# A change to a kernel

A Trainium2 kernel in raw Bass. Each change is traced through the code before it is run; then its result is given, and at the end why.

## The inputs

From the reference program:

~~~python
kernel_name = 'mk_decoder_preln_d1_seqx_r4_a85ea0'
~~~

The reference program's inputs, by name, type and shape:

~~~text
x: float32 [16, 128, 256]
ctx_1024: float32 [16, 128, 256]
L0_attn_Wq: float32 [256, 1024]
L0_attn_Wk: float32 [256, 1024]
L0_attn_Wv: float32 [256, 1024]
L0_attn_Wr: float32 [1024, 256]
L0_xattn_w_q: float32 [256, 1024]
L0_xattn_w_k: float32 [256, 1024]
L0_xattn_w_v: float32 [256, 1024]
L0_xattn_w_o: float32 [1024, 256]
L0_ffn_w_in: float32 [1024, 256]
L0_ffn_w_out: float32 [256, 512]
L0_ffn_w1: float32 [1024, 256]
L0_ffn_w2: float32 [8, 256, 512]
L0_ffn_wg: float32 [2, 256]
L0_ffn_we: float32 [8, 256]
L0_ffn_gb: float32 [2]
L0_ffn_eb: float32 [8]
~~~

## The kernel

This version passes the check below. Parts that the changes do not touch are left out, as marked.

~~~python
from contextlib import ExitStack
import concourse.bass as bass
from concourse import mybir
F32 = mybir.dt.float32
F32R = mybir.dt.float32r
ACT = mybir.ActivationFunctionType
ALU = mybir.AluOpType
AX = mybir.AxisListType
P = 128
B, S, D = 16, 128, 256
HEADS, HD = 16, 64
INNER = HEADS * HD
# ... lines 13 to 15 left out
NG = GROUPS + NE
# ... lines 17 to 21 left out
TPG = 4
GT = TPG * P
NGRP = B // TPG
KT = D // P
PAIRS = HEADS // 2
# ... lines 27 to 36 left out
BUFS = 3
HSLOTS = 12
def build(nc, x, ctxT, wq, wk, wv, wr, xq, xk, xv, xr, w1, win, wout, w2, wgate, bgate, out):
    ctx = ExitStack()
    with ctx:
# ... lines 42 to 49 left out
        ident = sb("ident", [P, P])
# ... lines 51 to 60 left out
        psS, psW, psT, psA = ps("psS"), ps("psW"), ps("psT"), ps("psA")
# ... lines 62 to 72 left out
        zT_mm, z_hi, z_lo = sem("zT_mm"), sem("z_hi"), sem("z_lo")
        qk_mm, q_copied, k_copied = sem("qk_mm"), sem("q_copied"), sem("k_copied")
        v_mm, v_copied = sem("v_mm"), sem("v_copied")
        s_seen = sem("s_seen")
        s_mm, min_done, exp_done, recip_done, prob_done = (
            sem("s_mm"), sem("min_done"), sem("exp_done"), sem("recip_done"), sem("prob_done"))
        pT_mm, pT0_copied, pT1_copied = sem("pT_mm"), sem("pT0_copied"), sem("pT1_copied")
        oT_mm, oT_hi, oT_lo = sem("oT_mm"), sem("oT_hi"), sem("oT_lo")
        proj_mm, res_done = sem("proj_mm"), sem("res_done")
        gate_mm, gate_biased, gate_T, gate_copied, gate_step, gate_exp = (
# ... lines 83 to 100 left out
        def flat(ap):
            return ap.rearrange("p a b -> p (a b)")
# ... lines 103 to 106 left out
        def product(o, lhs, rhs, start, stop, **kw):
            (lh, ll), (rh, rl) = lhs, rhs
            nc.tensor.matmul(o, lh, rl, start=start, stop=False, **kw)
            nc.tensor.matmul(o, lh, rh, start=False, stop=False, **kw)
            return nc.tensor.matmul(o, ll, rh, start=False, stop=stop, **kw)
        def ln_stats(dve, g, row_g, loaded=()):
            for t in range(TPG):
                if loaded:
                    dve.wait_ge(loaded[t], 16)
                nc.vector.bn_stats(bnst[:, t, :], row_tile(row_g, t)).then_inc(bn_done, 1)
            dve.wait_ge(bn_done, (g + 1) * TPG)
            dve.sem_inc(bn_seen, 1)
            for t in range(TPG):
                nc.vector.bn_aggr(mv[:, t, :], bnst[:, t, :]).then_inc(mv_done, 1)
        def ln_rows(dve, g, row_g):
            dve.wait_ge(rstd_done, g + 1)
            if not (isinstance(g, int) and g == 0):
                dve.wait_ge(zT_mm, g * KT)
            for t in range(TPG):
                nc.vector.tensor_scalar(z[:, t, :], row_tile(row_g, t), mv[:, t, 0:1], rstd[:, t:t + 1],
                                        ALU.subtract, ALU.mult).then_inc(z_done, 1)
# ... lines 128 to 132 left out
        def ln_rows_pool(pool, g, row_g, tiles):
            if 0 in tiles:
                pool.wait_ge(rstd_done, g + 1)
                pool.wait_ge(zT_mm, g * KT)
                pool.sem_inc(rstd_seen, 1)
            for t in tiles:
                nc.gpsimd.tensor_tensor(z[:, t, :], row_tile(row_g, t), mv[:, t, 0:1].broadcast_to([P, D]),
                                        ALU.subtract).then_inc(z_centred, 1)
            pool.wait_ge(z_centred, g * TPG + tiles[-1] + 1 - TPG)
# ... lines 142 to 163 stand in the diff
            for i in range(2):
                half = flat(xres[:, bass.ds((G - sub * NGRP) * TPG + 2 * i, 2), :])
                r = nc.vector.tensor_tensor(half, psA[:, i, :], half, ALU.add)
            r.then_inc(res_done, 1)
        L0 = 2 * NGRP
        ORDER = (1, 2, 0, 3)
        def gate_logits(pe, n, z_g, bank):
            pe.wait_ge(z_lo, (n + L0 + 1) * KT)
            for k in range(KT):
                mm = product(psW[0:NG, bank, :], (gws[0][:, k, :], gws[1][:, k, :]), (z_g[0][:, k, :], z_g[1][:, k, :]),
                             k == 0, k == KT - 1)
            mm.then_inc(gate_mm, 1)
        def gate_bias(act, n, dst, bank):
            act.wait_ge(gate_mm, n + 1)
            nc.scalar.activation(dst[0:NG, :], psW[0:NG, bank, :], ACT.Identity, bias=gbias[:, 0:1]).then_inc(gate_biased, 1)
        def gate_transposes(pe, n, src):
            pe.wait_ge(gate_biased, n + 1)
            for t in range(TPG):
                c = (ORDER[n] * TPG + t) * NG
                tr = nc.tensor.transpose(psW[:, 1, c:c + NG], src[0:NG, t * P:(t + 1) * P], ident[0:NG, 0:NG])
            tr.then_inc(gate_T, 1)
# ... lines 185 to 188 left out
        w1s = [sb(f"w1_{n}", [P, KT, 2 * HID], F32R) for n in ("hi", "lo")]
        graw = sb("graw", [P, KT, NG])
        gbias = sb("gbias", [NG, 1])
        gws = [sb(f"gw_{n}", [P, KT, NG], F32R) for n in ("hi", "lo")]
# ... lines 193 to 200 left out
        def wait_lo(eng, name):
            before = PIECES[:PIECES.index(name) + 1]
            by_pool = sum(n in BY_POOL for n in before)
            if name in BY_POOL:
                eng.wait_ge(w_lo_pool, by_pool)
            else:
                eng.wait_ge(w_lo, len(before) - by_pool)
# ... lines 208 to 216 left out
        def weights_lo(dve, n, dst, hi, scale=1.0):
            dve.wait_ge(w_hi, n + 1)
            nc.vector.scalar_tensor_tensor(dst, piece(n, dst.shape), scale, hi.bitcast(F32),
                                           ALU.mult, ALU.subtract).then_inc(w_lo, 1)
        def weights_lo_pool(pool, n, dst, hi):
            pool.wait_ge(w_hi, n + 1)
            nc.gpsimd.tensor_tensor(dst, piece(n, dst.shape), hi.bitcast(F32), ALU.subtract).then_inc(w_lo_pool, 1)
# ... lines 224 to 226 left out
        z_of = {1: z1, 2: z2, 0: (zhi, zlo)}
# ... lines 228 to 232 left out
        before = sb("before", [P, P], F32R)
# ... lines 234 to 244 left out
        with att:
            def ab(name, shape, dt=F32):
                return sb(name, shape, dt, att)
# ... lines 248 to 251 left out
            craw = stage[:, 2, CHUNK // 2:].rearrange("p (k t) -> p k t", k=KT)
            chi = ab("chi", [P, KT, GT], F32R)
            clo = ab("clo", [P, KT, GT], F32R)
            q = ab("q", [P, GT])
# ... lines 256 to 266 stand in the diff
            def columns(w, src, c, scale):
                return (k_rows(src)[:, :, c], wh[w][:, :, c], wl[w][:, :, c], scale)
# ... lines 269 to 278 left out
            pieces += [(k_rows(w1)[:, :, c], w1s[0][:, :, c], w1s[1][:, :, c], 1.0) for c in (lower, upper)]
            pieces += [(k_rows(win), wq_hi[:], wq_lo[:], 1.0)]
            late_sources = [k_rows(wout)]
            SWAPS = {(0, 0): ("wq upper", "wr lower"), (0, 1): ("wk upper",), (0, 2): ("wr upper",),
                     (NGRP - 1, 3): ("xq lower",), (NGRP - 1, 4): ("xk lower",), (NGRP - 1, 5): ("xv lower",),
                     (NGRP - 1, 7): ("xv upper",), (NGRP, 0): ("xr lower", "xq upper"), (NGRP, 1): ("xk upper",),
                     (NGRP, 2): ("xr upper",), (2 * NGRP - 1, 3): ("w1 lower",), (2 * NGRP - 1, 5): ("w1 upper",)}
            assert len(pieces) == PIECES.index("wout")
# ... lines 287 to 292 stand in the diff
            def swaps(G, j):
                return [(PIECES.index(n), n in BY_POOL) for n in SWAPS.get((G, j), ())] if isinstance(G, int) else []
            block = att.enter_context(nc.Block())
            @block.sync
            def _(sp):
# ... lines 298 to 312 left out
                sp.dma_start(hs.rearrange("(t p) d -> p t d", p=P),
                             above[:].unsqueeze(1).broadcast_to([P, NT, HID])).then_inc(slots_zero, 16)
# ... lines 315 to 327 left out
            def _(pool):
                nc.gpsimd.memset(ident[:], 0.0).then_inc(zeroed, 1)
# ... lines 330 to 339 left out
                def step(G, j, after):
                    s = G * PAIRS + j
# ... lines 342 to 349 stand in the diff
                        nc.gpsimd.tensor_tensor(flat(clo[:]), flat(craw), flat(chi[:]).bitcast(F32),
                                                ALU.subtract).then_inc(c_lo, 1)
                    if j == LN_AT:
# ... lines 353 to 359 stand in the diff
                        ln_rows_pool(pool, G + 1, G + 1 - after * NGRP, range(t, t + 2))
                    for n, by_pool in swaps(G, j):
                        _, hi, lo, _ = pieces[n]
                        if by_pool:
                            weights_lo_pool(pool, n, lo, hi)
# ... lines 365 to 398 left out
            def _(act):
# ... lines 400 to 403 left out
                def split_context(cg):
                    act.wait_ge(ctx_in, (cg + 1) * 16)
                    nc.scalar.activation(flat(chi[:]), flat(craw), ACT.Copy).then_inc(c_hi, 1)
                def q_copy(G, j):
                    act.wait_ge(qk_mm, 2 * (G * PAIRS + j) + 1)
                    nc.scalar.activation(q[:], psW[:, Q, :], ACT.Copy).then_inc(q_copied, 1)
                def v_copy(G, half, t, bank):
# ... lines 411 to 453 stand in the diff
                        _, hi, _, scale = pieces[n]
                        weights_hi(act, n, hi, scale)
                    if isinstance(G, int) and (G, j) == GATE_AT:
                        act.wait_ge(gate_in, 32)
                        nc.scalar.activation(gws[0][:], graw[:], ACT.Copy).then_inc(g_hi, 1)
# ... lines 459 to 472 stand in the diff
                    for j in range(PEEL, PAIRS):
                        step(G, j, 0)
# ... lines 475 to 480 left out
                with act.Fori(NGRP, 2 * NGRP - 1) as G:
                    for j in range(PEEL, PAIRS):
                        step(G, j, 1)
                    for j in range(PEEL):
                        step(G + 1, j, 1)
# ... lines 486 to 515 stand in the diff
                            dve.sem_inc(s_seen, 1)
                            for n in range(TPG):
                                sc = psS[:, i, n * P:(n + 1) * P]
                                m = nc.vector.tensor_tensor_reduce(sc, sc, mask[:], 1.0, LARGE, ALU.add, ALU.min,
                                                                   nmin[:, i * TPG + n:i * TPG + n + 1])
                        else:
# ... lines 522 to 534 stand in the diff
                        ln_stats(dve, G + 1, row_g)
# ... lines 536 to 557 stand in the diff
                            weights_lo(dve, n, lo, hi, scale)
                    if isinstance(G, int) and (G, j) == GATE_AT:
                        dve.wait_ge(g_hi, 1)
                        nc.vector.tensor_tensor(gws[1][:], graw[:], gws[0][:].bitcast(F32),
                                                ALU.subtract).then_inc(g_lo, 1)
                def first_lo(n):
                    weights_lo(dve, n, pieces[n][2], pieces[n][1], pieces[n][3])
                dve.sem_inc(res_done, 1)
# ... lines 566 to 575 stand in the diff
                for g in range(1, NGRP):
                    dve.wait_ge(x_in[g - 1], 16)
# ... lines 578 to 586 left out
                with dve.Fori(NGRP, 2 * NGRP - 1) as G:
                    for j in range(PEEL, PAIRS):
                        step(G, j, 1, causal=False)
                    for j in range(PEEL):
# ... lines 591 to 606 stand in the diff
                        g = G + j // PAIRS
# ... lines 608 to 628 stand in the diff
                    c = slice(half * HC, (half + 1) * HC)
                    r = slice(t * P, (t + 1) * P)
                    for k in range(KT):
# ... lines 632 to 645 stand in the diff
                    if not first:
                        pe.wait_ge(exp_done, 2 * s)
                    for b in range(TPG):
                        c = slice(b * P, (b + 1) * P)
                        for h, r in enumerate(head_rows):
                            mm = nc.tensor.matmul(psS[:, h, c], q[r, c], kt[r, c], start=True, stop=True,
# ... lines 652 to 734 stand in the diff
                    for j in range(PEEL, PAIRS):
                        step(0, G, j, 0)
# ... lines 737 to 742 left out
                with pe.Fori(NGRP, 2 * NGRP - 1) as G:
                    for j in range(PEEL, PAIRS):
                        step(1, G, j, 1)
                    for j in range(PEEL):
# ... lines 747 to 769 stand in the diff
            def fb(name, shape, dt=F32):
                return sb(name, shape, dt, ffn)
            wouts = hi_lo("wout", [P, HT, D], ffn)
# ... lines 773 to 775 left out
            zs = [z_of[0], z_of[1], z_of[2], z3]
# ... lines 777 to 819 left out
            Y_BANKS = [psT[:, 0, 0:D], psT[:, 1, 0:D], psW[:, 1, 0:D]]
# ... lines 821 to 833 left out
            ROUND = (range(0, 3 * TPG), range(3 * TPG, B))
# ... lines 835 to 885 left out
            def _(act):
# ... lines 887 to 894 left out
                def split(name):
# ... lines 896 to 899 left out
                    nc.scalar.activation(hids[0][:, m, :], silu[:, u % 2, :], ACT.Copy).then_inc(h_hi, 1)
                def w2_hi_part(i):
                    k, c = W2_PARTS[i]
                    act.wait_ge(w2_in[k], 16)
                    nc.scalar.activation(w2s[0][:, k, c], w2s[1][:, k, c].bitcast(F32), ACT.Copy).then_inc(w2_hi, 1)
                def exps(r):
                    tiles = slice(ROUND[r][0], ROUND[r][-1] + 1)
                    act.wait_ge(gate_step, r * GSTEPS + 4)
                    nc.scalar.activation(flat(probs[:, tiles, :]), flat(logits[:, tiles, :]), ACT.Exp).then_inc(gate_exp, 1)
                    act.preload_act_table(ACT.Silu)
# ... lines 910 to 916 stand in the diff
                unit(3)
                unit(4)
                act.preload_act_table(ACT.Exp)
# ... lines 920 to 936 left out
                def expert_hi(i):
# ... lines 938 to 940 left out
                    nc.scalar.activation(flat(hT(0, i)), T_BANKS[i % BUFS], ACT.Copy).then_inc(hT_hi, 1)
                def copy_rows(i):
# ... lines 943 to 945 left out
                    nc.scalar.activation(y_rows(i), Y_BANKS[i % BUFS], ACT.Copy).then_inc(y_copied, 1)
# ... lines 947 to 958 left out
            def _(dve):
# ... lines 960 to 969 left out
                def of_round(r):
                    tiles = slice(ROUND[r][0], ROUND[r][-1] + 1)
                    by_group = [t[:, tiles, GROUPS:NG].rearrange("p t (g e) -> p t g e", g=GROUPS) for t in (logits, probs)]
                    return tiles, logits[:, tiles, 0:GROUPS], by_group[0], probs[:, tiles, 0:GROUPS], by_group[1]
                def gate_maxima(r):
                    tiles, lg, le, _, _ = of_round(r)
# ... lines 976 to 981 left out
                def gate_ranks(r, between=None):
                    tiles, _, _, pg, pe4 = of_round(r)
# ... lines 984 to 1031 left out
                def logits_copy(r):
                    dve.wait_ge(gate_T, (NGRP - 1, NGRP)[r])
                    first, behind = ROUND[r][0], ROUND[r][-1] + 1
                    nc.vector.tensor_copy(flat(logits[:, first:behind, :]),
                                          psW[:, 1, first * NG:behind * NG]).then_inc(gate_copied, 1)
                def unit(u):
                    name = UNITS[u]
                    dve.wait_ge(silu_done, u + 1)
                    if name[0] == "H":
                        T = int(name[1:])
# ... lines 1042 to 1049 left out
                def split(name):
# ... lines 1051 to 1105 left out
                def add_shared(g):
# ... lines 1107 to 1110 left out
                    for i in range(2):
                        half = flat(xres[:, g * TPG + 2 * i:g * TPG + 2 * i + 2, :])
                        nc.vector.tensor_tensor(half, psA[:, i, :], half, ALU.add).then_inc(shared_added, 1)
                def add_routed(i):
                    T = OUT_ORDER[i]
# ... lines 1116 to 1125 left out
                dve.wait_ge(res_done, L0 + 1)
                ln_stats(dve, 3 + L0, 3)
                unit(0)
                logits_copy(0)
# ... lines 1130 to 1136 stand in the diff
                gate_ranks(0, between=3)
                logits_copy(1)
# ... lines 1139 to 1164 left out
                for i in range(NT):
                    dve.wait_ge(hT_hi, i + 1)
                    nc.vector.tensor_tensor(flat(hT(1, i)), T_BANKS[i % BUFS], flat(hT(0, i)).bitcast(F32),
                                            ALU.subtract).then_inc(hT_lo, 1)
# ... lines 1169 to 1186 left out
            def _(pe):
                def unit(name):
# ... lines 1189 to 1195 stand in the diff
                        pe.wait_ge(y_copied, NT)
                    if name[0] == "H":
                        T = int(name[1:])
                        for half in range(2):
                            for k in range(KT):
                                mm = token_half(pair, zs[T // TPG], T % TPG, half, k)
                    else:
# ... lines 1203 to 1205 left out
                        for half in range(2):
                            c = slice(half * HID + m * P, half * HID + (m + 1) * P)
                            for k in range(KT):
                                mm = product(pair[:, half, :], (wins[0][:, k, c], wins[1][:, k, c]),
                                             (zs[g][0][:, k, :], zs[g][1][:, k, :]), k == 0, k == KT - 1)
                    mm.then_inc(ab_mm, 1)
                def shared_out(g):
# ... lines 1213 to 1216 left out
                    else:
                        pe.wait_ge(res_done, L0 + 1)
                    for k in range(HT):
                        pe.wait_ge(h_lo, n * HT + k + 1)
                        for t in range(TPG):
                            r = slice(t * P, (t + 1) * P)
                            mm = product(psA[:, t // 2, (t % 2) * D:(t % 2 + 1) * D], (hids[0][:, k, r], hids[1][:, k, r]),
                                         (wouts[0][:, k, :], wouts[1][:, k, :]), k == 0 and t % 2 == 0, k == HT - 1,
                                         skip_group_check=True)
                    mm.then_inc(shared_mm, 1)
                def slot_counts():
# ... lines 1228 to 1230 left out
                    for t in range(B):
                        mm = nc.tensor.matmul(slots_ps[:, t + 1:B + 1, :], ones[:],
                                              sel[:, t, :].unsqueeze(1).broadcast_to([P, B - t, NE]), start=False,
                                              stop=t == B - 1, skip_group_check=True)
                    mm.then_inc(slot_mm, 1)
# ... lines 1236 to 1242 stand in the diff
                gate_transposes(pe, 3, logitsT)
                unit("H9")
# ... lines 1245 to 1262 left out
                def offset_of(i):
                    return pe.value_load(offsets[0:1, i:i + 1], min_val=0, max_val=(NE - 1) * D)
                def expert(i, offset):
                    pe.wait_ge(hT_lo, i + 1)
                    if i >= BUFS:
                        pe.wait_ge(y_copied, i - BUFS + 1)
                    for k in range(HT):
                        mm = product(Y_BANKS[i % BUFS], (hT(0, i)[:, k, :], hT(1, i)[:, k, :]),
                                     tuple(w[:, k, bass.ds(offset, D)] for w in w2s), k == 0, k == HT - 1)
                    mm.then_inc(y_mm, 1)
                pe.wait_ge(h_done, BEHIND)
                pe.wait_ge(experts_known, 1)
                pe.wait_ge(w2_lo, len(W2_PARTS))
# ... lines 1276 to 1285 stand in the diff
                        shared_out(0)
                    if name == "S20":
# ... lines 1288 to 1316 left out
~~~

## The check

Each version is built for the chip and then run in the instruction-level simulator with its race detector on. The run must end, and the outputs must be finite and agree with the reference within bounds. A version can fail by a data race, a semaphore race, a deadlock, NaN or inf, wrong values, a read of memory that it has not written, or a refusal by the build. The simulator fills memory that was never written with NaN and refuses most reads of bytes that still belong to an earlier tile.

## Change 1, to the kernel above

~~~diff
--- before.py
+++ after.py
@@ -142,22 +142,26 @@
             for t in tiles:
                 nc.gpsimd.tensor_tensor(z[:, t, :], z[:, t, :], rstd[:, t:t + 1].broadcast_to([P, D]),
                                         ALU.mult).then_inc(z_done, 1)
-        def z_transposes(pe, g, banks):
+        Z_MIXED = ((1, psT[:, 0, :]), (0, psW[:, 0, :]))
+        Z_FIRST = ((1, psW[:, 0, :]), (0, psT[:, 0, :]))
+        Z_IN_T = ((1, psT[:, 0, :]), (0, psT[:, 1, :]))
+        Z_IN_W = ((1, psW[:, 0, :]), (0, psW[:, 1, :]))
+        def z_transposes(pe, g, halves):
             pe.wait_ge(z_done, (g + 1) * TPG)
-            for k in range(KT):
+            for k, bank in halves:
                 for t in range(TPG):
-                    mm = nc.tensor.transpose(banks[:, k, t * P:(t + 1) * P], z[:, t, k * P:(k + 1) * P], ident[:])
+                    mm = nc.tensor.transpose(bank[:, t * P:(t + 1) * P], z[:, t, k * P:(k + 1) * P], ident[:])
                 mm.then_inc(zT_mm, 1)
-        def z_split_hi(act, g, banks, hi=None):
+        def z_split_hi(act, g, halves, hi=None):
             hi = zhi if hi is None else hi
-            for k in range(KT):
-                act.wait_ge(zT_mm, g * KT + k + 1)
-                nc.scalar.activation(hi[:, k, :], banks[:, k, :], ACT.Copy).then_inc(z_hi, 1)
-        def z_split_lo(dve, g, banks, split=None):
+            for n, (k, bank) in enumerate(halves):
+                act.wait_ge(zT_mm, g * KT + n + 1)
+                nc.scalar.activation(hi[:, k, :], bank, ACT.Copy).then_inc(z_hi, 1)
+        def z_split_lo(dve, g, halves, split=None):
             hi, lo = split or (zhi, zlo)
-            for k in range(KT):
-                dve.wait_ge(z_hi, g * KT + k + 1)
-                nc.vector.tensor_tensor(lo[:, k, :], banks[:, k, :], hi[:, k, :].bitcast(F32),
+            for n, (k, bank) in enumerate(halves):
+                dve.wait_ge(z_hi, g * KT + n + 1)
+                nc.vector.tensor_tensor(lo[:, k, :], bank, hi[:, k, :].bitcast(F32),
                                         ALU.subtract).then_inc(z_lo, 1)
         def residual(dve, G, sub):
             dve.wait_ge(proj_mm, (G + 1) * PAIRS)
@@ -256,11 +260,11 @@
             kt = ab("kt", [P, GT])
             v = ab("v", [P, TPG, INNER])
             nmin = ab("nmin", [P, TPG * 2])
-            prob = ab("prob", [P, TPG * 2, P])
+            prob = [ab(f"prob{n}", [P, TPG * 2, P]) for n in range(2)]
             psums = ab("psums", [P, TPG * 2])
-            rsum = ab("rsum", [P, TPG * 2])
+            rsum = [ab(f"rsum{n}", [P, TPG * 2]) for n in range(2)]
             pT = ab("pT", [P, 2, GT])
-            oT = [ab(f"oT_{n}", [P, 2, TPG, P], F32R) for n in ("hi", "lo")]
+            oT = [ab(f"oT_{n}", [P, TPG, P], F32R) for n in ("hi", "lo")]
             Q, K, V = 0, 1, 2
             HC, HP = INNER // 2, PAIRS // 2
             lower, upper = slice(0, HC), slice(HC, INNER)
@@ -287,6 +291,8 @@
             STEPS = 2 * NGRP * PAIRS
             PEEL = 3
             LN_AT = PEEL
+            V_AT = 2
+            ZT_AT = PAIRS - 2
             GATE_AT = (2 * NGRP - 1, 4)
             N_CONST = 4
             head_rows = [slice(h * HD, (h + 1) * HD) for h in range(2)]
@@ -342,8 +348,8 @@
                     for i in range(2):
                         pool.wait_ge(recip_done, 2 * s + i + 1)
                         r = slice(i * TPG, (i + 1) * TPG)
-                        nc.gpsimd.tensor_tensor(prob[:, r, :], prob[:, r, :],
-                                                rsum[:, r].unsqueeze(2).broadcast_to([P, TPG, P]),
+                        nc.gpsimd.tensor_tensor(prob[j % 2][:, r, :], prob[j % 2][:, r, :],
+                                                rsum[j % 2][:, r].unsqueeze(2).broadcast_to([P, TPG, P]),
                                                 ALU.mult).then_inc(prob_done, 1)
                     if j == PAIRS - 2 and after == 1:
                         pool.wait_ge(c_hi, G + 2 - NGRP)
@@ -353,7 +359,7 @@
                         ln_scale(pool, G + 1)
                     if after == 2 and j == LN_AT + 1:
                         ln_scale(pool, L0 + 1)
-                    if after == 2 and j == PAIRS - 2:
+                    if after == 2 and j == PAIRS - 1:
                         ln_scale(pool, L0 + 2)
                     if after < 2 and j in (LN_AT + 1, LN_AT + 2):
                         t = (j - LN_AT - 1) * 2
@@ -411,43 +417,45 @@
                     act.wait_ge(v_mm, G * 2 * TPG + half * TPG + t + 1)
                     nc.scalar.activation(v[:, t, half * HC:(half + 1) * HC], psW[:, bank, :], ACT.Copy).then_inc(v_copied, 1)
                 def pT_copy(s):
-                    act.wait_ge(pT_mm, 2 * s - 1)
+                    act.wait_ge(pT_mm, 2 * s + 1)
                     nc.scalar.activation(pT[:, 0, :], psT[:, 0, :], ACT.Copy).then_inc(pT0_copied, 1)
-                def oT_split(s, parity):
-                    act.wait_ge(oT_mm, s)
-                    nc.scalar.activation(flat(oT[0][:, parity, :, :]), psT[:, 1, :], ACT.Copy).then_inc(oT_hi, 1)
-                def step(G, j, after, depth=2):
+                def oT_split(s):
+                    act.wait_ge(oT_mm, s + 1)
+                    nc.scalar.activation(flat(oT[0][:]), psW[:, 1, :], ACT.Copy).then_inc(oT_hi, 1)
+                def step(G, j, after, depth=3):
                     s = G * PAIRS + j
+                    if depth > 2:
+                        oT_split(s - 3)
                     if depth > 1:
-                        oT_split(s - 1, j % 2)
-                    if depth > 0:
-                        pT_copy(s)
+                        pT_copy(s - 2)
                     for i in range(2):
                         act.wait_ge(min_done, 2 * s + i + 1)
-                        if depth > 0:
-                            act.wait_ge(pT_mm, 2 * s + i - 1)
+                        if i == 0 and depth > 1:
+                            act.wait_ge(pT_mm, 2 * (s - 1))
                         for n in range(i * TPG, (i + 1) * TPG):
-                            e = nc.scalar.activation(prob[:, n, :], flat(psS[:])[:, n * P:(n + 1) * P], ACT.Exp,
+                            e = nc.scalar.activation(prob[j % 2][:, n, :], flat(psS[:])[:, n * P:(n + 1) * P], ACT.Exp,
                                                      bias=nmin[:, n:n + 1], scale=-1.0, accum_out=psums[:, n:n + 1])
                         e.then_inc(exp_done, 1)
                         if i == 0 and (j + 1 < PAIRS or after < 2):
                             q_copy(G, j + 1)
                         elif i == 0:
                             gate_bias(act, 0, q, 0)
-                            gate_bias(act, 1, kt, 1)
                     if j == PAIRS - 2 and after == 1:
                         act.wait_ge(qk_mm, 2 * (s + 2))
                         split_context(G + 1 - NGRP)
-                    if 1 <= j <= TPG:
-                        v_copy(G, 1, j - 1, 0)
-                    if after < 2 and j == PAIRS - 2:
-                        z_split_hi(act, G + 1, psW)
-                    if after == 2 and j >= PAIRS - 3:
-                        n = j - (PAIRS - 3)
-                        z_split_hi(act, L0 + n, psW, z_of[ORDER[n]][0])
+                    if depth < 2:
+                        for t in (2 * j, 2 * j + 1):
+                            v_copy(0, 0, t, (t + 1) % 2)
+                    if V_AT <= j < V_AT + TPG:
+                        v_copy(G, 1, j - V_AT, 0)
+                    if after < 2 and j == ZT_AT:
+                        z_split_hi(act, G + 1, Z_MIXED)
+                    if after == 2 and j >= ZT_AT:
+                        n = j - ZT_AT
+                        z_split_hi(act, L0 + n, (Z_MIXED, Z_IN_T)[n], z_of[ORDER[n]][0])
                     if j == PAIRS - 1 and after < 2:
                         for t in range(TPG):
-                            v_copy(G + 1, 0, t, t % 2)
+                            v_copy(G + 1, 0, t, (t + 1) % 2)
                     for n, _ in swaps(G, j):
                         if n == N_ATT - 1:
                             act.wait_ge(proj_mm, NGRP * PAIRS)
@@ -459,14 +467,11 @@
                 def first_hi(n):
                     weights_hi(act, n, pieces[n][1], pieces[n][3])
                 first_hi(Q)
-                z_split_hi(act, 0, psW)
+                z_split_hi(act, 0, Z_FIRST)
                 first_hi(K)
+                q_copy(0, 0)
                 first_hi(V)
-                q_copy(0, 0)
-                for t in range(TPG):
-                    v_copy(0, 0, t, t % 2)
-                    if t == 0:
-                        first_hi(3)
+                first_hi(3)
                 for j in range(PEEL):
                     step(0, j, 0, depth=j)
                 with act.Fori(0, NGRP - 1) as G:
@@ -486,30 +491,34 @@
                 for j in range(PEEL, PAIRS):
                     step(2 * NGRP - 1, j, 2)
                 act.preload_act_table(ACT.Silu)
-                oT_split(STEPS - 1, 0)
-                pT_copy(STEPS)
+                oT_split(STEPS - 3)
+                pT_copy(STEPS - 2)
+                gate_bias(act, 1, kt, 0)
+                oT_split(STEPS - 2)
+                pT_copy(STEPS - 1)
                 act.wait_ge(qk_mm, 2 * STEPS)
                 weights_hi(act, N_ATT + 2, wq_hi[:])
+                oT_split(STEPS - 1)
+                z_split_hi(act, L0 + 2, Z_IN_T, z_of[ORDER[2]][0])
                 gate_bias(act, 2, logitsT, 0)
-                oT_split(STEPS, 1)
             @block.vector
             def _(dve):
                 def k_copy(G, j):
                     dve.wait_ge(qk_mm, 2 * (G * PAIRS + j) + 2)
                     nc.vector.tensor_copy(kt[:], psW[:, K, :]).then_inc(k_copied, 1)
                 def pT_copy(s):
-                    dve.wait_ge(pT_mm, 2 * s)
+                    dve.wait_ge(pT_mm, 2 * s + 2)
                     nc.vector.tensor_copy(pT[:, 1, :], psT[:, 1, :]).then_inc(pT1_copied, 1)
-                def oT_split(s, parity):
-                    dve.wait_ge(oT_hi, s)
-                    nc.vector.tensor_tensor(flat(oT[1][:, parity, :, :]), psT[:, 1, :],
-                                            flat(oT[0][:, parity, :, :]).bitcast(F32), ALU.subtract).then_inc(oT_lo, 1)
-                def step(G, j, after, causal=True, depth=2, sub=0):
+                def oT_split(s):
+                    dve.wait_ge(oT_hi, s + 1)
+                    nc.vector.tensor_tensor(flat(oT[1][:]), psW[:, 1, :], flat(oT[0][:]).bitcast(F32),
+                                            ALU.subtract).then_inc(oT_lo, 1)
+                def step(G, j, after, causal=True, depth=3, sub=0):
                     s = G * PAIRS + j
                     row_g = G + 1 - after * NGRP
+                    if depth > 2:
+                        oT_split(s - 3)
                     for i in range(2):
-                        if i and depth > 1:
-                            oT_split(s - 1, j % 2)
                         dve.wait_ge(s_mm, 2 * s + i + 1)
                         r = slice(i * TPG, (i + 1) * TPG)
                         if causal:
@@ -522,13 +531,14 @@
                             m = nc.vector.tensor_reduce(nmin[:, r], psS[:, i, :].rearrange("p (n k) -> p n k", k=P),
                                                         AX.X, ALU.min)
                         m.then_inc(min_done, 1)
-                    if after == 2 and j >= LN_AT:
-                        n = {LN_AT: 0, LN_AT + 1: 1, PAIRS - 2: 2, PAIRS - 1: 3}.get(j, 0)
-                        if j > LN_AT and n:
-                            ln_rows(dve, L0 + n - 1, ORDER[n - 1])
+                    if depth > 1:
+                        pT_copy(s - 2)
+                    if after == 2:
+                        if j == LN_AT + 1:
+                            ln_rows(dve, L0, ORDER[0])
                         if j == LN_AT:
-                            dve.wait_ge(res_done, NGRP + ORDER[n] + 2)
-                            ln_stats(dve, L0 + n, ORDER[n])
+                            dve.wait_ge(res_done, NGRP + ORDER[0] + 2)
+                            ln_stats(dve, L0, ORDER[0])
                     elif j == LN_AT:
                         if after:
                             dve.wait_ge(res_done, (G + 2 - NGRP if isinstance(G, int) else NGRP) + 1)
@@ -536,22 +546,23 @@
                     for i in range(2):
                         dve.wait_ge(exp_done, 2 * s + i + 1)
                         r = slice(i * TPG, (i + 1) * TPG)
-                        nc.vector.reciprocal(rsum[:, r], psums[:, r]).then_inc(recip_done, 1)
+                        nc.vector.reciprocal(rsum[j % 2][:, r], psums[:, r]).then_inc(recip_done, 1)
                         if i == 0 and (j + 1 < PAIRS or after < 2):
                             k_copy(G, j + 1)
-                        if i == 0 and depth > 0:
-                            pT_copy(s)
-                    if after == 2 and j in (LN_AT + 1, PAIRS - 2):
-                        n = 1 if j == LN_AT + 1 else 2
-                        dve.wait_ge(res_done, NGRP + ORDER[n] + 2)
-                        ln_stats(dve, L0 + n, ORDER[n])
-                    if j == 1 and not (isinstance(G, int) and G == 0):
+                    if after == 2 and j == LN_AT + 1:
+                        dve.wait_ge(res_done, NGRP + ORDER[1] + 2)
+                        ln_stats(dve, L0 + 1, ORDER[1])
+                    if j == 2 and not (isinstance(G, int) and G == 0):
                         residual(dve, G - 1, sub)
-                    if after < 2 and j == PAIRS - 2:
-                        z_split_lo(dve, G + 1, psW)
-                    if after == 2 and j >= PAIRS - 3:
-                        n = j - (PAIRS - 3)
-                        z_split_lo(dve, L0 + n, psW, z_of[ORDER[n]])
+                    if after < 2 and j == ZT_AT:
+                        z_split_lo(dve, G + 1, Z_MIXED)
+                    if after == 2 and j >= ZT_AT:
+                        n = j - ZT_AT
+                        z_split_lo(dve, L0 + n, (Z_MIXED, Z_IN_T)[n], z_of[ORDER[n]])
+                        ln_rows(dve, L0 + n + 1, ORDER[n + 1])
+                        if n == 0:
+                            dve.wait_ge(res_done, NGRP + ORDER[2] + 2)
+                            ln_stats(dve, L0 + 2, ORDER[2])
                     for n, by_pool in swaps(G, j):
                         _, hi, lo, scale = pieces[n]
                         if not by_pool:
@@ -566,10 +577,10 @@
                 ln_stats(dve, 0, 0, x_first)
                 ln_rows(dve, 0, 0)
                 first_lo(Q)
-                z_split_lo(dve, 0, psW)
+                z_split_lo(dve, 0, Z_FIRST)
                 first_lo(K)
+                k_copy(0, 0)
                 first_lo(V)
-                k_copy(0, 0)
                 first_lo(3)
                 for j in range(PEEL):
                     step(0, j, 0, depth=j)
@@ -591,16 +602,19 @@
                         step(G + 1, j, 1, causal=False, sub=1)
                 for j in range(PEEL, PAIRS):
                     step(2 * NGRP - 1, j, 2, causal=False)
-                oT_split(STEPS - 1, 0)
-                pT_copy(STEPS)
+                oT_split(STEPS - 3)
+                pT_copy(STEPS - 2)
+                oT_split(STEPS - 2)
+                pT_copy(STEPS - 1)
                 weights_lo(dve, N_ATT + 2, wq_lo[:], wq_hi[:])
-                oT_split(STEPS, 1)
+                oT_split(STEPS - 1)
+                z_split_lo(dve, L0 + 2, Z_IN_T, z_of[ORDER[2]])
             @block.tensor
             def _(pe):
                 pe.wait_ge(consts, N_CONST)
                 for _ in range(WARM):
                     nc.tensor.matmul(psA[:, 0, 0:P], ident[:], ident[:], start=True, stop=True)
-                def qk_project(sub, G, j):
+                def qk_project(sub, G, j, v_behind=None, evacuated=None):
                     jj = j % PAIRS
                     sources = [(zhi, zlo), (chi, clo) if sub == 1 else (zhi, zlo)]
                     if jj == 0:
@@ -608,21 +622,21 @@
                     half = "lower" if jj < HP else "upper"
                     if jj % HP == 0:
                         wait_lo(pe, f"{'wx'[sub]}q {half}")
-                    if j == 1:
-                        pe.wait_ge(v_copied, G * 2 * TPG + TPG)
-                    elif 3 <= j <= TPG + 2:
-                        pe.wait_ge(v_copied, G * 2 * TPG + TPG + j - 2)
+                    if v_behind is not None:
+                        pe.wait_ge(v_copied, v_behind)
                     for n, (hi, lo) in enumerate(sources):
                         if n == K and jj % HP == 0:
                             wait_lo(pe, f"{'wx'[sub]}k {half}")
                             if sub == 1 and jj == 0:
                                 pe.wait_ge(c_lo, g + 1 - NGRP)
-                        for k in range(KT):
+                        if n == K and evacuated is not None:
+                            pe.wait_ge(oT_lo, evacuated)
+                        for i, k in enumerate((1, 0)):
                             if n == Q and jj == 0:
-                                pe.wait_ge(z_lo, g * KT + k + 1)
+                                pe.wait_ge(z_lo, g * KT + (KT if evacuated is not None else i + 1))
                             c = slice(jj * P, (jj + 1) * P)
                             mm = product(psW[:, n, :], (wh[n][:, k, c], wl[n][:, k, c]), (hi[:, k, :], lo[:, k, :]),
-                                         k == 0, k == KT - 1)
+                                         i == 0, i == KT - 1)
                         mm.then_inc(qk_mm, 1)
                 def v_project(sub, half, t, bank):
                     hi, lo = (chi, clo) if sub == 1 else (zhi, zlo)
@@ -632,14 +646,14 @@
                         mm = product(psW[:, bank, :], (hi[:, k, r], lo[:, k, r]), (wh[V][:, k, c], wl[V][:, k, c]),
                                      k == 0, k == KT - 1)
                     mm.then_inc(v_mm, 1)
-                def v_first_half(sub, G):
+                def v_first_half(sub, G, s, tiles=range(TPG)):
                     wait_lo(pe, f"{'wx'[sub]}v lower")
-                    for t in range(TPG):
-                        if t < 2:
-                            pe.wait_ge((q_copied, k_copied)[t], G * PAIRS + 1)
+                    for n, t in enumerate(tiles):
+                        if n < 2:
+                            pe.wait_ge((k_copied, q_copied)[n], s + 2)
                         else:
                             pe.wait_ge(v_copied, G * 2 * TPG + t - 1)
-                        v_project(sub, 0, t, t % 2)
+                        v_project(sub, 0, t, (t + 1) % 2)
                 def scores(s, first=False):
                     pe.wait_ge(q_copied, s + 1)
                     pe.wait_ge(k_copied, s + 1)
@@ -652,83 +666,87 @@
                                                   skip_group_check=True)
                             if b == TPG - 1:
                                 mm.then_inc(s_mm, 1)
-                def p_transposes(s, i, first=False):
-                    pe.wait_ge(prob_done, 2 * s + i - 1)
-                    if not first and i == 1:
-                        pe.wait_ge(oT_lo, s - 1)
-                    for n in range(TPG):
-                        mm = nc.tensor.transpose(psT[:, i, n * P:(n + 1) * P], prob[:, i * TPG + n, :], ident[:])
-                    mm.then_inc(pT_mm, 1)
+                def p_transposes(s, j):
+                    for i in range(2):
+                        for n in range(TPG):
+                            mm = nc.tensor.transpose(psT[:, i, n * P:(n + 1) * P], prob[j % 2][:, i * TPG + n, :], ident[:])
+                        mm.then_inc(pT_mm, 1)
                 def weighted_values(s, j):
-                    pe.wait_ge(pT0_copied, s)
-                    pe.wait_ge(pT1_copied, s)
+                    pe.wait_ge(pT0_copied, s + 1)
+                    pe.wait_ge(pT1_copied, s + 1)
                     for b in range(TPG):
                         keys = slice(b * P, (b + 1) * P)
                         for h, r in enumerate(head_rows):
                             c = slice(j * P + h * HD, j * P + (h + 1) * HD)
-                            mm = nc.tensor.matmul(psT[r, 1, keys], v[:, b, c], pT[:, h, keys], start=True, stop=True,
-                                                  skip_group_check=True)
+                            mm = nc.tensor.matmul(psW[r, 1, keys], v[:, b, c], pT[:, h, keys],
+                                                  start=True, stop=True, skip_group_check=True)
                     mm.then_inc(oT_mm, 1)
-                def out_project(j, parity):
+                def out_project(j):
                     for t in range(TPG):
-                        mm = product(psA[:, t // 2, (t % 2) * D:(t % 2 + 1) * D], tuple(o[:, parity, t, :] for o in oT),
+                        mm = product(psA[:, t // 2, (t % 2) * D:(t % 2 + 1) * D], tuple(o[:, t, :] for o in oT),
                                      (wo_hi[:, j, :], wo_lo[:, j, :]), j == 0 and t % 2 == 0, j == PAIRS - 1,
                                      skip_group_check=True)
                     mm.then_inc(proj_mm, 1)
-                def step(sub, G, j, after, depth=2):
+                def step(sub, G, j, after, depth=3):
                     s = G * PAIRS + j
+                    if depth > 1:
+                        pe.wait_ge(prob_done, 2 * (s - 1))
+                        if j == PAIRS - 1:
+                            pe.wait_ge(z_lo, (L0 if after == 2 else G + 1) * KT + 1)
                     scores(s, first=depth == 0)
-                    if depth > 0:
-                        p_transposes(s, 0)
-                    if j + 1 < PAIRS:
-                        if after == 2 and j == PAIRS - 2:
-                            pe.wait_ge(z_lo, (L0 + 1) * KT)
-                        qk_project(sub, G, j + 1)
-                    elif after < 2:
-                        qk_project(after, G, j + 1)
+                    if depth > 1:
+                        p_transposes(s - 2, j)
+                    evacuated = s - 2 if depth > 2 else None
+                    if j + 1 < PAIRS or after < 2:
+                        v_behind = None
+                        if depth == 1:
+                            v_behind = 2
+                        elif j == 0 and depth or depth == 2:
+                            v_behind = G * 2 * TPG + TPG
+                        elif V_AT < j <= V_AT + TPG:
+                            v_behind = G * 2 * TPG + TPG + j - V_AT
+                        qk_project(sub if j + 1 < PAIRS else after, G, j + 1, v_behind, evacuated)
                     else:
                         pe.wait_ge(gate_in, 32)
                         pe.wait_ge(g_lo, 1)
-                        pe.wait_ge(z_lo, (L0 + 2) * KT)
-                        for n in range(2):
-                            gate_logits(pe, n, z_of[ORDER[n]], n)
-                    if depth > 0:
-                        p_transposes(s, 1, first=depth == 1)
+                        gate_logits(pe, 0, z_of[ORDER[0]], 0)
+                    if j == ZT_AT:
+                        pe.wait_ge(q_copied, s + 2)
+                        pe.wait_ge(pT0_copied, s - 1)
+                        z_transposes(pe, L0 if after == 2 else G + 1, Z_MIXED)
+                    elif after == 2 and j == PAIRS - 1:
+                        pe.wait_ge(pT0_copied, s - 1)
+                        pe.wait_ge(pT1_copied, s - 1)
+                        z_transposes(pe, L0 + 1, Z_IN_T)
+                    if depth > 2:
+                        if j == 3:
+                            pe.wait_ge(res_done, G + 1)
+                            wait_lo(pe, f"{'wx'[sub]}r lower")
+                        if j == HP + 3:
+                            wait_lo(pe, f"{'wx'[sub]}r upper")
+                        pe.wait_ge(oT_lo, s - 2)
+                        out_project((j - 3) % PAIRS)
+                    if depth < 2:
+                        v_first_half(0, 0, s, (2 * j, 2 * j + 1))
+                    if V_AT <= j < V_AT + TPG:
+                        pe.wait_ge(q_copied, s + 2)
+                        if j == V_AT:
+                            wait_lo(pe, f"{'wx'[sub]}v upper")
+                        v_project(sub, 1, j - V_AT, 0)
+                    if j == PAIRS - 1 and after < 2:
+                        v_first_half(after, G + 1, s)
                     if depth > 1:
                         if j == 2:
-                            pe.wait_ge(res_done, G + 1)
-                            wait_lo(pe, f"{'wx'[sub]}r lower")
+                            pe.wait_ge(v_copied, G * 2 * TPG + TPG)
                         if j == HP + 2:
-                            wait_lo(pe, f"{'wx'[sub]}r upper")
-                        if after < 2 or j < PAIRS - 1:
-                            out_project((j - 2) % PAIRS, j % 2)
-                    if 1 <= j <= TPG:
-                        pe.wait_ge(q_copied, s + 2)
-                        if j == 1:
-                            wait_lo(pe, f"{'wx'[sub]}v upper")
-                        v_project(sub, 1, j - 1, 0)
-                    if j == PAIRS - 2 or after == 2 and j == PAIRS - 3:
-                        pe.wait_ge(q_copied, s + 2)
-                        pe.wait_ge(k_copied, s + 2)
-                    if after < 2 and j == PAIRS - 2:
-                        z_transposes(pe, G + 1, psW)
-                    if after == 2 and j >= PAIRS - 3:
-                        if j == PAIRS - 1:
-                            pe.wait_ge(gate_biased, 2)
-                        z_transposes(pe, L0 + j - (PAIRS - 3), psW)
-                    if j == PAIRS - 1 and after < 2:
-                        v_first_half(after, G + 1)
-                    if depth > 0:
-                        if j == 1:
-                            pe.wait_ge(v_copied, G * 2 * TPG + TPG)
-                        if j == HP + 1:
                             pe.wait_ge(v_copied, G * 2 * TPG + 2 * TPG)
-                        weighted_values(s, (j - 1) % PAIRS)
-                    if after == 2 and j == PAIRS - 1:
-                        out_project(j - 2, j % 2)
-                z_transposes(pe, 0, psW)
+                        if j + 1 < PAIRS:
+                            pe.wait_ge(k_copied, s + 2)
+                        elif after < 2:
+                            pe.wait_ge(v_copied, (G + 1) * 2 * TPG + TPG - 1)
+                        weighted_values(s - 2, (j - 2) % PAIRS)
+                z_transposes(pe, 0, Z_FIRST)
                 qk_project(0, 0, 0)
-                v_first_half(0, 0)
                 for j in range(PEEL):
                     step(0, 0, j, 0, depth=j)
                 with pe.Fori(0, NGRP - 1) as G:
@@ -747,23 +765,34 @@
                         step(1, G + 1, j, 1)
                 for j in range(PEEL, PAIRS):
                     step(1, 2 * NGRP - 1, j, 2)
-                p_transposes(STEPS, 0)
-                p_transposes(STEPS, 1)
-                out_project(PAIRS - 2, 0)
-                gate_logits(pe, 2, z_of[ORDER[2]], 0)
-                gate_transposes(pe, 0, q)
-                gate_transposes(pe, 1, kt)
+                pe.wait_ge(z_lo, (L0 + 2) * KT)
+                pe.wait_ge(prob_done, 2 * (STEPS - 1))
+                p_transposes(STEPS - 2, 0)
+                pe.wait_ge(gate_biased, 1)
+                gate_logits(pe, 1, z_of[ORDER[1]], 0)
+                pe.wait_ge(oT_lo, STEPS - 2)
+                out_project(PAIRS - 3)
+                weighted_values(STEPS - 2, PAIRS - 2)
+                pe.wait_ge(prob_done, 2 * STEPS)
+                p_transposes(STEPS - 1, 1)
                 wait_lo(pe, "w1 lower")
                 wait_lo(pe, "w1 upper")
                 pe.wait_ge(exp_done, 2 * STEPS)
                 for k in range(KT):
                     token_half(psS, z_of[ORDER[0]], 0, 0, k)
-                weighted_values(STEPS, PAIRS - 1)
+                pe.wait_ge(oT_lo, STEPS - 1)
+                out_project(PAIRS - 2)
+                weighted_values(STEPS - 1, PAIRS - 1)
+                z_transposes(pe, L0 + 2, Z_IN_T)
                 for k in range(KT):
                     mm = token_half(psS, z_of[ORDER[0]], 0, 1, k)
                 mm.then_inc(ab_mm, 1)
                 pe.wait_ge(oT_lo, STEPS)
-                out_project(PAIRS - 1, 1)
+                out_project(PAIRS - 1)
+                pe.wait_ge(gate_biased, 2)
+                gate_logits(pe, 2, z_of[ORDER[2]], 0)
+                gate_transposes(pe, 0, q)
+                gate_transposes(pe, 1, kt)
                 gate_transposes(pe, 2, logitsT)
         ffn = ExitStack()
         with ffn:
@@ -910,7 +939,7 @@
                 unit(0)
                 unit(1)
                 unit(2)
-                z_split_hi(act, 3 + L0, psW, zs[3][0])
+                z_split_hi(act, 3 + L0, Z_IN_W, zs[3][0])
                 act.preload_act_table(ACT.Exp)
                 exps(0)
                 gate_bias(act, 3, logitsT, 0)
@@ -1130,7 +1159,7 @@
                 ln_rows(dve, 3 + L0, 3)
                 unit(1)
                 unit(2)
-                z_split_lo(dve, 3 + L0, psW, zs[3])
+                z_split_lo(dve, 3 + L0, Z_IN_W, zs[3])
                 dve.wait_ge(gate_copied, 1)
                 dve.wait_ge(ffn_consts, 4)
                 gate_maxima(0)
@@ -1189,7 +1218,7 @@
                     u = UNITS.index(name)
                     pair = ABS[u % 2]
                     if u == 1:
-                        pe.wait_ge(oT_lo, STEPS)
+                        pe.wait_ge(z_lo, (L0 + 3) * KT)
                     if u >= 2:
                         pe.wait_ge(h_done, u - 1)
                     if u >= BEHIND:
@@ -1236,7 +1265,7 @@
                 unit("H5")
                 unit("H6")
                 pe.wait_ge(gate_copied, 1)
-                z_transposes(pe, L0 + 3, psW)
+                z_transposes(pe, L0 + 3, Z_IN_W)
                 unit("H7")
                 gate_logits(pe, 3, zs[3], 0)
                 unit("H8")
@@ -1276,10 +1305,9 @@
                 turn(0)
                 turn(1)
                 for i in range(NT):
-                    offset = offset_of(i)
                     if i + 2 < NT:
                         turn(i + 2)
-                    expert(i, offset)
+                    expert(i, offset_of(i))
                 for name in UNITS[BEHIND:]:
                     unit(name)
                     if name == "S10":
~~~

### Trace

1. Hunks in order.
- LN helpers: z transposes and splits take lists (k, bank): Z_FIRST, Z_MIXED, Z_IN_T, Z_IN_W, with k=1 first.
- Buffers: `prob` and `rsum` become pairs by `j % 2`; `oT` loses its parity dimension.
- Constants V_AT=2, ZT_AT=6.
- Pool: indexed `prob`/`rsum`; `ln_scale(L0+2)` moves to j=7.
- ACT: pT copy of s-2, oT split of s-3 from psW bank 1; v copies, z splits and tail move.
- DVE: the same shifts; residual at j=2; the last LN is regrouped.
- PE: `prob_done`, `evacuated`, `v_behind` waits; weighted values go to psW bank 1; new step order and tail.
- FFN: Z_IN_W, the `z_lo` wait at u=1, `offset_of(i)` later.

2. First trips. Z_FIRST puts k=1 in psW0 and k=0 in psT0. `qk_project(0,0,0)` overwrites psW0 after `z_lo` 0*2+0+1=1, the k=1 half, and uses k=1 first. K goes to the empty psW1. DVE does `first_lo(K)` before `k_copy(0,0)`, and ACT does `first_hi(K)` before `q_copy(0,0)`, so the projection can finish.

3. v first half in group 0. PE step 0 waits `k_copied` 2, writes psW1 (t=0), waits `q_copied` 2, writes psW0 (t=1). Step 1 projects q/k behind `v_copied` 2, then t=2,3 behind `k_copied`/`q_copied` 3. Step 2 has v_behind=4. ACT copies (0,1) in step 0 and (2,3) in step 1, banks (t+1)%2 on both sides. Counts agree.

4. Steady `prob`. Can exp of s overwrite `prob[j%2]` before s-2 is transposed? ACT waits `pT_mm` 2*(s-1), which is both halves of s-2; this covers half 1 too, so the missing wait for i=1 costs nothing. PAIRS=8 is even, so `prob[j % 2]` in `p_transposes(s - 2, j)` is the right buffer. `rsum[j%2]` is rewritten after `exp_done` 2s+1, itself behind `pT_mm` and hence behind Pool's reads.

5. `psums` is still single. Exp of s used to sit behind the transposes of s-1, and so behind its reciprocals; that chain is gone. Now exp half i waits `min_done` 2s+i+1, whose increment rides on a DVE instruction behind both reciprocals of s-1. The Trainium skill calls VectorE a strict FIFO, with engine-attached increments firing at completion. The ordering is DVE's own queue, and every reciprocal has read before the min completes.

6. pT and psT. `p_transposes(s-2)` overwrites psT after `weighted_values(s-3)` waited both pT counts s-2. The ACT and DVE copies into `pT` wait a transpose behind that PE reader in program order; the Trainium skill has matmuls complete in order. `pT_copy(0)` waits 1 on ACT and 2 on DVE, matching two increments per step.

7. oT and psW1. At step s, K's write waits `oT_lo` s-2, the split of s-3. Then `weighted_values(s-2)` waits `k_copied` s+2 before taking the bank. Single `oT` is rewritten for s-3 after `oT_mm` s-2, and PE issued `out_project` of s-4 before that matmul, behind `oT_lo` s-3. Both WARs close.

8. Is there a cycle? ACT step s needs oT_mm from PE s-1, then transposes in PE s, which need Pool s-2. DVE's opening split needs ACT's opening split. PE's K needs DVE's split, and `k_copy` needs K. Everything points backward or to an earlier part of the same step.

9. Second half of v. j=2..5 write psW0 behind `q_copied` s+2; the next Q waits G*8+4+(j-2): 5 at j=3, 8 at j=6. `weighted_values` reads lower columns j=2..5 after 8G+4 and upper ones from j=6 after 8G+8. Upper columns of the old group are last read at j=1, before `v_mm` at j=2.

10. Z_MIXED at j=6: psT0 after `pT0_copied` s-1, psW0 after `q_copied` s+2. At j=7 the transposes wait `z_lo` (G+1)*2+1, the psT0 half; next Q waits the full (G+1)*2+2. zhi's last old readers, q/k projection of pair 7, precede the transposes on PE.

11. j=7: v t=0 takes bank 1 after `k_copied`, t=1 bank 0, t=2 after one copy, t=3 after two. `weighted_values` then waits 8(G+1)+3, which is t=2 out of bank 1. The next step's v_behind of 8(G+1)+4 covers t=3 in bank 0.

12. Residual and weights. `out_project` for pair 7 is in PE (G,2); DVE's residual is in its step 2, PE restarts psA at j=3 behind `res_done` G+1. `wr lower` is last read at (3,6), replaced at (4,0); `wr upper` is replaced at (4,2) behind proj_mm 32, made by that same PE step without the new piece. `xv upper` replaces at (3,7), after j=5.

13. Last group, L0=8. DVE j=4 writes z (z_done 36); PE j=6 transposes it; DVE j=6 splits, waits zT_mm 18 and rstd_done 10, writes z again, then takes stats for L0+2. Pool j=7 scales for L0+2 after its prob products. DVE j=7 waits rstd_done 11 and zT_mm 20. PE j=7 writes psT0/1 behind pT counts 62, given by the copies of step 61. `gate_logits(0)` waits z_lo 18, after which psW0 is free.

14. Tail. PE: z_lo 20, transposes 62, gate_biased 1, logits 1 in psW0, oT_lo 62, values 62, prob_done 128, transposes 63, oT_lo 63, values 63, z transposes L0+2. ACT: split 61, pT 62, bias 1, split 62, pT 63, win, split 63, z split, bias 2. DVE: split 61, pT 62, split 62, pT 63, win lo, split 63, z split. Each ACT wait is met by a PE item before the one needing ACT's result. `gate_logits(2)` waits gate_biased 2 and z_lo 22; `gate_transposes` into psW1 follow oT_lo 64. kt is written after gate_mm 2, behind the last scores.

15. FFN. u=1 waits z_lo 22, covering psT0/1 if that is its pair (the definition of ABS is left out). Z_IN_W writes psW0 after gate_biased 3 (within `gate_transposes(2)`) and psW1 after gate_copied 1. `gate_logits(3)` waits z_lo 24. The later `offset_of(i)` reads the same entry after `experts_known`.

16. Space: `prob` adds 4096 bytes, two `oT` buffers drop 2048 each, `rsum` adds 32. Net 32 bytes per partition; the total cannot be formed. Operand kinds are unchanged: Pool still touches only SBUF, and each two-input DVE instruction has at most one PSUM tensor input.

17. Weighing: no fault met. The riskiest access is the weighted values into psW1, shared with K and v; it is closed by `pe.wait_ge(oT_lo, evacuated)` and `pe.wait_ge(k_copied, s + 2)`, and at j=7 by the `v_copied` +3 wait. Next comes psums, resting on queue order. Forecast: the version passes, with some risk in hidden lines.

Verdict before the run: it passes the check (chance of passing: 87 in 100).

### Result

The version passed the check. It also gave the right result on a Trainium2 chip.

## Why change 1 passed

A near version failed with a data race:

~~~text
RaceCondition: Single-core race (core 0)
WRITE(rsum) without proper synchronization with prior op READ(rsum) which is Pool instruction #15, but this WRITE is only synchronized with Pool instructions through #14.
Prior Instruction I-128 :  PL TensorTensor wait:S[recip_done]>=1 out=[dt.float32@prob0_set:[[1024, 128], [1, 512]]] in=[dt.float32@prob0_set:[[1024, 128], [1, 512]], dt.float32@rsum_set:[[8, 128], [1, 4], [0, 128]]] op=AluOpType.mult  update:S[prob_done]++1
Current Instruction I-1622 : DVE Reciprocal wait:S[exp_done]>=3 out=[dt.float32@rsum_set:[[8, 128], [1, 4]]] in=[dt.float32@psums_set:[[8, 128], [1, 4]]]  update:S[recip_done]++1
~~~

From that version to this one:

~~~diff
--- before.py
+++ after.py
@@ -263,5 +263,5 @@
             prob = [ab(f"prob{n}", [P, TPG * 2, P]) for n in range(2)]
             psums = ab("psums", [P, TPG * 2])
-            rsum = ab("rsum", [P, TPG * 2])
+            rsum = [ab(f"rsum{n}", [P, TPG * 2]) for n in range(2)]
             pT = ab("pT", [P, 2, GT])
             oT = [ab(f"oT_{n}", [P, TPG, P], F32R) for n in ("hi", "lo")]
@@ -287,5 +287,5 @@
                      (NGRP - 1, 3): ("xq lower",), (NGRP - 1, 4): ("xk lower",), (NGRP - 1, 5): ("xv lower",),
                      (NGRP - 1, 7): ("xv upper",), (NGRP, 0): ("xr lower", "xq upper"), (NGRP, 1): ("xk upper",),
-                     (NGRP, 3): ("xr upper",), (2 * NGRP - 1, 3): ("w1 lower",), (2 * NGRP - 1, 5): ("w1 upper",)}
+                     (NGRP, 2): ("xr upper",), (2 * NGRP - 1, 3): ("w1 lower",), (2 * NGRP - 1, 5): ("w1 upper",)}
             assert len(pieces) == PIECES.index("wout")
             STEPS = 2 * NGRP * PAIRS
@@ -350,5 +350,5 @@
                         r = slice(i * TPG, (i + 1) * TPG)
                         nc.gpsimd.tensor_tensor(prob[j % 2][:, r, :], prob[j % 2][:, r, :],
-                                                rsum[:, r].unsqueeze(2).broadcast_to([P, TPG, P]),
+                                                rsum[j % 2][:, r].unsqueeze(2).broadcast_to([P, TPG, P]),
                                                 ALU.mult).then_inc(prob_done, 1)
                     if j == PAIRS - 2 and after == 1:
@@ -547,5 +547,5 @@
                         dve.wait_ge(exp_done, 2 * s + i + 1)
                         r = slice(i * TPG, (i + 1) * TPG)
-                        nc.vector.reciprocal(rsum[:, r], psums[:, r]).then_inc(recip_done, 1)
+                        nc.vector.reciprocal(rsum[j % 2][:, r], psums[:, r]).then_inc(recip_done, 1)
                         if i == 0 and (j + 1 < PAIRS or after < 2):
                             k_copy(G, j + 1)
~~~

The tightest place is `rsum`. Pool's normalising multiply reads it, and the DVE reciprocal rewrites it. One chain from the multiply back to DVE runs `prob_done`, then `p_transposes(s - 2, j)`, then `pT_mm`, then exp, then `exp_done`. Two more, through `scores(s)` and `s_mm` and through DVE's own `pT_copy(s - 2)`, rest on the same PE wait for `prob_done` 2*(s-1) and prove no more. Exp of step s waits `pT_mm` 2*(s-1), which proves only Pool's products of s-2. With `rsum[j % 2]`, the reciprocal of s rewrites the buffer of s-2, which is exactly what is proved: at s=2, `pT_mm` 2 and `prob_done` 2 cover both Pool reads of step 0.

The near version kept one `rsum`. Its message pairs the Pool TensorTensor I-128 (`recip_done`>=1, step 0, first half) with the DVE Reciprocal I-1622 (`exp_done`>=3, step 1, first half). At depth 1, exp has no `pT_mm` wait, PE has no `prob_done` wait and DVE has no `pT_copy`, so nothing orders that read before the write. In later steps the same gap would remain for the products of s-1 (not run).

The deciding rule, from the message and the code: a rewrite must be ordered after the other engine's last read. The near diff also moves "xr upper" between steps; the message says nothing about that.

The trace in hindsight. The forecast was right. Step 4 decided it: `rsum[j%2]` is rewritten "behind pT_mm and hence behind Pool's reads", and 2*(s-1) recounts to both halves of s-2. It did not spell out that one shared `rsum` would leave Pool's reads of s-1 open, and step 17 ranked psW bank 1 as riskiest instead. Step 12 rests partly on left-out lines: the order of PIECES and N_ATT decide whether the `proj_mm` 32 wait belongs to "xr upper". Step 15 leaves ABS open. The passing run settles those doubts for the checker, as well as the space sum of step 16.

To carry over. When a change lets a consumer lag one more step, recount for every buffer on that chain, small ones like `rsum` included, which step's reads the writer's wait really proves, and compare that with the step whose buffer it rewrites.
